# A change to a kernel

A Trainium2 kernel in raw Bass. Each change is traced through the code before it is run; then its result is given, and at the end why.

## The inputs

From the reference program:

~~~python
kernel_name = 'mk_sandwich_d1_jaxref_r8_afa092'
_drawn_inputs = setup_inputs
def setup_inputs(seed: int=0):
    np.random.seed(seed)
    _w = jnp.asarray
    def _L0_attn_setup():
        import jax, jax.numpy as jnp
        import numpy as np
        B, S, E, H = (4, 512, 128, 16)
        D = E // H
        def _phi(x):
            return jax.nn.elu(x) + 1.0
        key = jax.random.key(seed)
        k1, k2, k3 = jax.random.split(key, 3)
        x = jax.random.normal(k1, (B, S, E), dtype=jnp.float32)
        W_qkv = jax.random.normal(k2, (E, 3 * E), dtype=jnp.float32) * E ** (-0.5)
        b_qkv = jnp.zeros((3 * E,), dtype=jnp.float32)
        W_proj = jax.random.normal(k3, (E, E), dtype=jnp.float32) * E ** (-0.5)
        b_proj = jnp.zeros((E,), dtype=jnp.float32)
        return {'x': x, 'W_qkv': W_qkv, 'b_qkv': b_qkv, 'W_proj': W_proj, 'b_proj': b_proj}
    _L0_attn_in = _L0_attn_setup()
    def _L0_ffn_setup():
        import jax, jax.numpy as jnp
        import numpy as np
        EPS = 1e-05
        LN_EPS = 1e-05
        NUM_EXPERTS = 8
        TOP_K = 2
        HIDDEN = 128
        INTER = 256
        def _swiglu(x, wg, wu, wd):
            return jax.nn.silu(x @ wg) * (x @ wu) @ wd
        key = jax.random.key(seed)
        ks = jax.random.split(key, 10)
        B, S, H, I, E = (8, 512, HIDDEN, INTER, NUM_EXPERTS)
        std_h = 1.0 / np.sqrt(H)
        std_i = 1.0 / np.sqrt(I)
        return {'x': jax.random.normal(ks[0], (B, S, H), dtype=jnp.float32), 'ln_scale': jnp.ones((H,), dtype=jnp.float32), 'ln_bias': jnp.zeros((H,), dtype=jnp.float32), 'gate_w': jax.random.normal(ks[1], (E, H), dtype=jnp.float32) * 0.01, 'Wg': jax.random.normal(ks[2], (E, H, I), dtype=jnp.float32) * std_h, 'Wu': jax.random.normal(ks[3], (E, H, I), dtype=jnp.float32) * std_h, 'Wd': jax.random.normal(ks[4], (E, I, H), dtype=jnp.float32) * std_i, 'sWg': jax.random.normal(ks[5], (H, I), dtype=jnp.float32) * std_h, 'sWu': jax.random.normal(ks[6], (H, I), dtype=jnp.float32) * std_h, 'sWd': jax.random.normal(ks[7], (I, H), dtype=jnp.float32) * std_i}
    _L0_ffn_in = _L0_ffn_setup()
    _d = {'L0_attn_x': _L0_attn_in['x'], 'L0_attn_W_qkv': _L0_attn_in['W_qkv'], 'L0_attn_b_qkv': _L0_attn_in['b_qkv'], 'L0_attn_W_proj': _L0_attn_in['W_proj'], 'L0_attn_b_proj': _L0_attn_in['b_proj'], 'L0_ffn_ln_scale': _L0_ffn_in['ln_scale'], 'L0_ffn_ln_bias': _L0_ffn_in['ln_bias'], 'L0_ffn_gate_w': _L0_ffn_in['gate_w'], 'L0_ffn_Wg': _L0_ffn_in['Wg'], 'L0_ffn_Wu': _L0_ffn_in['Wu'], 'L0_ffn_Wd': _L0_ffn_in['Wd'], 'L0_ffn_sWg': _L0_ffn_in['sWg'], 'L0_ffn_sWu': _L0_ffn_in['sWu'], 'L0_ffn_sWd': _L0_ffn_in['sWd']}
    _x0 = _d['L0_attn_x']
    _d['L0_attn_x'] = jax.random.normal(jax.random.fold_in(jax.random.key(seed), 1), (8, 1024, 128), dtype=_x0.dtype)
    del _x0
    return _d
def setup_inputs(seed=0):
    import zlib
    import numpy as np
    out = dict(_drawn_inputs(seed))
    spreads = {'L0_attn_b_qkv': (0.0, 0.1),
     'L0_attn_b_proj': (0.0, 0.1),
     'L0_ffn_ln_scale': (1.0, 0.2),
     'L0_ffn_ln_bias': (0.0, 0.1)}
    factors = {}
    for name, (base, spread) in spreads.items():
        noise = np.random.default_rng([zlib.crc32(name.encode()), seed]).standard_normal(out[name].shape)
        drawn = base * np.exp(spread * noise) if base else spread * noise
        out[name] = jnp.asarray(drawn.astype(out[name].dtype))
    for name, factor in factors.items():
        out[name] = (out[name] * factor).astype(out[name].dtype)
    return out
~~~

## The kernel

This version passes the check below. Parts that the changes do not touch are left out, as marked.

~~~python
import concourse.bass as bass
from concourse import mybir
from contextlib import ExitStack
import math
P = 128
E = 128
B, S = 8, 1024
NT = S // P
HEADS, D = 16, 8
INTER = 256
IC = INTER // P
NE = 8
# ... lines 13 to 25 left out
C_GROUPS = ((0, 1, 8), (1, 2, 8), (3, 2, 8), (5, 2, 6), (7, 1, 4))
C_HELD = 3
QU = 8
GROUPS = UNITS // QU
HALF = QU // 2
HALVES = UNITS // HALF
YB = 4
FIRST = 5
WINDOW = 2
N1 = 32
N2 = UNITS - N1
J1 = N1 // QU
SEG = 3 * NE
FIRST_DONE = 48
SECOND_DONE = 64
LN_EPS = 1e-5
EPS = 1e-5
SHIFT = 17
WARM = 24
# ... lines 45 to 62 stand in the diff
LOGITS_AT = 18
COUNT_AT = 24
X_AHEAD = 3
SLOTS7_FROM = 5
MAIN_FROM = 5
ROUTER_FROM = 18
WEIGHTS_FROM = 21
SLOTS_FROM = 22
TABLE_FROM = 24
U_AFTER = 12
UT_AFTER = (14, 16)
EXP_AFTER = {4: SEVENTH, 20: B - 1}
SCATTER_AFTER = (4, 20)
MID = 8
PADS_AFTER = 27
TABLE1_AT = tuple(range(1, 36, 2))
C_LOAD_AT = (51, 53, 55, 57, 59)
# ... lines 80 to 89 left out
def program(nc, x, w_qkv, b_qkv, w_proj, b_proj, ln_scale, ln_bias, gate_w, wg, wu, wd, swg, swu, swd, out):
# ... lines 91 to 100 left out
    with ctx:
        def sb(name, shape, dt=f32):
            return ctx.enter_context(nc.sbuf_tensor(name, shape, dt))
# ... lines 104 to 116 left out
        head_mask = sb("head_mask", [P, HEADS])
# ... lines 118 to 126 left out
        ln_bi = sb("ln_bi", [P, 1])
        ln_bi_w = sb("ln_bi_w", [P, P])
        minus1 = sb("minus1", [P, 1])
        warm = sb("warm", [P, 1])
        rank_of = sb("rank_of", [P, NE])
        region = sb("region", [P, NE])
        tok2 = sb("tok2", [P, B * NT])
        powers = sb("powers", [P, QU])
        lower8 = sb("lower8", [P, NE, NE])
        unit_no = sb("unit_no", [P, UNITS])
        pad_rows = sb("pad_rows", [P, TILES * NE, ROW])
        keep = sb("keep", [P, B, KEEP])
        gu_stage = keep[:, B - 2:B, 0:NE // 2 * 2 * INTER]
        u_rows_ = sb("u_rows", [P, 2, NT, ROW])
        u_row = [u_rows_[:, i, :, :] for i in range(2)]
        slot_i = [sb(f"slot_i{i}", [P, 2 * NT], i32) for i in range(2)]
        spare_rows = keep[:, 4:6, :].rearrange("p b n -> p (b n)")[:, 0:TILES * NE * ROW].rearrange("p (e n) -> p e n", n=ROW)
# ... lines 144 to 150 stand in the diff
        kvm = sb("kvm", [P, E + HEADS])
        att = sb("att", [P, NT, E])
        eps_z = sb("eps_z", [P, 2, HEADS], bf16)
        zr = sb("zr", [P, 2, 2, HEADS])
        nb_r = [sb(f"nb_r{i}", [P, 2 * NT]) for i in range(2)]
        uT = sb("uT", [P, S])
        st_a = sb("st_a", [P, NT, 6])
        st_r = [sb(f"st_r{i}", [P, 2 * NT, 6]) for i in range(2)]
        sum_a, gap_a, mean_a = (sb(f"{i}_a", [P, NT]) for i in ("sum", "gap", "mean"))
        sum_r, gap_r, mean_r, var_r = (sb(f"{i}_r", [P, 2 * NT]) for i in ("sum", "gap", "mean", "var"))
        ve_a, nt_a, r_a = (sb(f"{i}_a", [P, NT]) for i in ("ve", "nt", "r"))
        ve_r, nt_r = sb("ve_r", [P, 3 * NT]), sb("nt_r", [P, 3 * NT])
        r_r = [sb(f"r_r{i}", [P, 3 * NT]) for i in range(2)]
        r_4 = sb("r_4", [P, NT])
        ve = sb("ve", [P, 2 * NT])
        nt_ = sb("nt_", [P, 2 * NT])
        lg = sb("lg", [P, NT, NE])
# ... lines 168 to 189 left out
        yb = [pk, pqT[:, :].rearrange("p (t n) -> p t n", n=E),
# ... lines 191 to 204 left out
        through = sb("through", [P, 1 + NE])
# ... lines 206 to 233 left out
        bank_p = [pb("bank_p0"), pb("bank_p1")]
        bank_g = [pb("bank_g0"), pb("bank_g1")]
        bank_h = [pb("bank_h0"), pb("bank_h1")]
        ring = [bank_g[0], bank_h[0], bank_g[1], bank_h[1]]
# ... lines 238 to 245 left out
        setup_ps = sem("setup_ps")
# ... lines 247 to 252 left out
        xnT_sb, q_exp, kv_exp, uT_sb, r_done = sem("xnT_sb"), sem("q_exp"), sem("kv_exp"), sem("uT_sb"), sem("r_done")
        xbT_sb = sem("xbT_sb")
        ssilu, sy_sb = sem("ssilu"), sem("sy_sb")
# ... lines 256 to 263 left out
        att_sb, pq_sb, pk_sb, kvm_sb = sem("att_sb"), sem("pq_sb"), sem("pk_sb"), sem("kvm_sb")
# ... lines 265 to 267 left out
        shid_sb = sem("shid_sb")
# ... lines 269 to 273 left out
        y_out = [[sem(f"y_out{i}_{t}") for t in range(TILES)] for i in range(YB)]
# ... lines 275 to 279 left out
        def of(b, n, k=0):
            return b * n + k
        def is_int(b):
            return isinstance(b, int)
        def w_unit(i):
            return wgu[0][:, i % WSLOTS, :]
        def pair(b):
            places = [wgu[1][:, i * NE // 2:(i + 1) * NE // 2, :].rearrange("p e n -> p (e n)") for i in range(2)]
            places += [pad_rows[:, :, :].rearrange("p e n -> p (e n)")[:, 0:2 * NT * E], u_rows_[:, :, :, :].rearrange("p a t n -> p (a t n)")[:, 0:2 * NT * E]]
            return places[b % SLOTS_C].rearrange("p (t c n) -> p t c n", c=2, n=E)
        def late(b):
            return is_int(b) and b >= B - LATE
        def uT_at(b):
            return xnT if is_int(b) and b == B - 1 else uT
        def kept(b, a, z):
            return keep[:, ds(b, 1), a:z].rearrange("p b n -> p (b n)")
        def schedule(step):
            for s in range(B):
# ... lines 298 to 303 stand in the diff
            return bank_h[n % 2]
        def has(b):
            return not is_int(b) or 0 <= b < B
        block = ctx.enter_context(nc.Block())
        @block.sync
        def _(sp):
            def load_x(b):
                if b >= 2:
                    sp.wait_ge(x_loaded[b % 2], 16 * (b // 2))
                sp.dma_start(kept(b, 0, NT * E), x_v[b, :, :]).then_inc(x_loaded[b % 2], 16)
            load_x(0)
            sp.dma_start(wqkv[:, :], w_qkv).then_inc(w_loaded, 16)
            for i in range(3):
                sp.dma_start(bias3[i:i + 1, :], b_qkv.rearrange("(a n) -> a n", a=1)).then_inc(w_loaded, 16)
            sp.dma_start(gate_t[:, :], gate_w.rearrange("e f -> f e"), allow_slow_non_contiguous=True).then_inc(w_loaded, 16)
            sp.dma_start(ln_sc[:, :], ln_scale.rearrange("(f a) -> f a", a=1)).then_inc(w_loaded, 16)
            sp.dma_start(ln_bi[:, :], ln_bias.rearrange("(f a) -> f a", a=1)).then_inc(w_loaded, 16)
# ... lines 321 to 326 left out
            for h in range(2):
                e = slice(h * NE // 2, (h + 1) * NE // 2)
                stage = gu_stage[:, h, :].rearrange("p (e n) -> p e n", e=NE // 2)
                sp.dma_start(stage[:, :, 0:INTER], wg[e, :, :].rearrange("e p n -> p e n")).then_inc(ew_loaded, 16)
                sp.dma_start(stage[:, :, INTER:2 * INTER], wu[e, :, :].rearrange("e p n -> p e n")).then_inc(ew_loaded, 16)
# ... lines 332 to 416 left out
        def _(pool):
# ... lines 418 to 453 left out
            link(g.affine_select(out=head_mask[:, :], in_=head_mask[:, :], compare_op=ALU.is_ge, fill=0.0, base=0, pattern=[[-D, HEADS]], channel_multiplier=1))
            pool.wait_ge(setup, n[0])
            g.affine_select(out=head_mask[:, :], in_=head_mask[:, :], compare_op=ALU.is_ge, fill=0.0, base=D - 1, pattern=[[D, HEADS]], channel_multiplier=-1).then_inc(consts, 1)
# ... lines 457 to 477 left out
                    at = TILES * k + t
                    g.indirect_dma_start(routed_dram, bass.IndirectOffsetOnAxis(ap=yi[:, h % (2 * YB), at:at + 1], axis=0), yb[h % YB][:, at, :], None).then_inc(y_out[h % YB][t], 16)
            for k in range(SEVENTH):
                scatter(k, k % 2)
            for n in range(SCATTER_AFTER[0]):
                scatter_y(n)
            scatter(SEVENTH, SEVENTH % 2)
            for n in range(*SCATTER_AFTER):
                scatter_y(n)
            scatter(B - 1, (B - 1) % 2)
            for n in range(SCATTER_AFTER[1], UNITS):
                scatter_y(n)
        @block.tensor
        def _(pe):
            mm = nc.tensor.matmul
            pe.wait_ge(consts, 1)
            def gate_sums():
# ... lines 495 to 512 stand in the diff
                for i in range(2):
                    if f == 0 and i == 1:
                        pe.wait_ge(xn_dve, 1)
                    if has(f - 2):
                        if i == 0:
                            pe.wait_ge(uT_sb, of(f, 2, -2))
                        else:
                            pe.wait_ge(rank_read, f - 1)
                    elif has(f - 1):
                        if i == 0:
                            pe.wait_ge(kvm_sb, f)
                        else:
                            pe.wait_ge(xnT_sb, 2 * f)
                    for t in range(4 * i, 4 * i + 4):
                        last = nc.tensor.transpose(bank_t[i][:, (t % 4) * P:(t % 4 + 1) * P], xn[:, t, 0:E], ident[:, :])
                    last.then_inc(xnT_ps, 1)
            def queries(f):
                for i in range(2):
                    pe.wait_ge(xnT_sb, of(f, 2, i + 1))
                    if not is_int(f) or f > 0:
                        pe.wait_ge(att_sb, of(f, 4, i - 1))
                    if f == 0:
                        mm(bank_p[i][:, :], wqkv[:, 0:E], xnT[:, i * 512:(i + 1) * 512], start=True, stop=False)
                        pe.wait_ge(bias_set, 1)
                        mm(bank_p[i][:, :], bias_bf[:, 0:E], ones_bf[:, :], start=False, stop=True).then_inc(q_ps, 1)
                    else:
# ... lines 539 to 555 stand in the diff
                    last = mm(bank_t[0][:, 0:E + 1], pk[:, t, :], v1[:, t, 0:E + 1], start=t == 0, stop=t == NT - 1)
                last.then_inc(sum_ps, 1)
            def shared(m, par, stage, tiles=range(4)):
                half = 1 if stage in (3, 5, 6) else 0
                H = m * 2 + half
                k = par * 2 + half
                first = is_int(m) and m == 0 and half == 0
                def gate_up(c, which):
                    bank = ring[(k + 2 * c + which) % 4]
                    last = mm(bank[:, :], swgu[:, which * INTER + c * P:which * INTER + (c + 1) * P], uT_at(m)[:, half * 512:(half + 1) * 512], start=True, stop=True)
                    last.then_inc(sup_ps if which else sgate_ps, 1)
                if first and stage == 0:
                    pe.wait_ge(setup_ps, 3)
                if stage in (0, 3):
                    pe.wait_ge(uT_sb, of(m, 2, half + 1))
                    if half:
                        pe.wait_ge(shid_sb, of(m, 4, 1))
                    gate_up(0, 0)
                if stage in (1, 3):
                    if half:
# ... lines 576 to 582 stand in the diff
                if stage in (4, 6):
                    pe.wait_ge(shid_sb, of(m, 4, 2 * half + 2))
                    for t in tiles:
                        for c in range(IC):
                            last = mm(ring[k % 4][:, t * P:(t + 1) * P], hid_s[:, half, c, t * P:(t + 1) * P], swdn[:, c * E:(c + 1) * E], start=c == 0, stop=c == IC - 1)
                    if t == 3:
                        last.then_inc(sy_ps, 1)
            def transpose_u(k, par, uses):
                for i in uses:
                    pe.wait_ge(u_act if i else u_dve, of(k, 1, 1))
                    if i == 1 and has(k + 1):
                        pe.wait_ge(kvm_sb, of(k, 1, 2))
                    if i == 1 and k == B - 1:
                        pe.wait_ge(uT_sb, 2 * k + 1)
                    for t in range(4 * i, 4 * i + 4):
                        last = nc.tensor.transpose(u_bank(k, i)[:, (t % 4) * P:(t % 4 + 1) * P], u_row[par][:, t, 0:E], ident[:, :])
                    last.then_inc(uT_ps, 1)
            def logits(k):
                for t in range(NT):
                    if t % 4 == 0:
                        pe.wait_ge(uT_sb, of(k, 2, t // 4 + 1))
                    last = mm(bank_t[1][:, t * NE:(t + 1) * NE], uT_at(k)[:, t * P:(t + 1) * P], gate_c[:, :], start=True, stop=True)
                last.then_inc(logit_ps, 1)
            def ranks(m):
                pe.wait_ge(oh_ready, of(m, 1, 1))
                o = bank_t[1]
                if m in (FIRST, B - 1):
                    mm(o[:, 128:128 + NE], ones_bf[:, 0:P], total_bf[:, :], start=True, stop=True)
                oh = oh_bf[:, :, :].rearrange("p t e -> p (t e)")
                mm(o[:, 64:128], tri[:, :], oh, start=True, stop=False)
                for s in range(1, NT):
                    mm(o[:, 64 + s * NE:128], ones_bf[:, 0:P], oh[:, 0:(NT - s) * NE], start=False, stop=False)
                mm(o[:, 64:128], ones_bf[:, 0:P], total_bf[:, :].unsqueeze(1).to_broadcast([P, NT, NE]), start=False, stop=True).then_inc(rank_ps, 1)
# ... lines 616 to 634 stand in the diff
                    if has(m) and stage == RANK_AT and m < SEVENTH:
# ... lines 636 to 641 stand in the diff
                for stage in range(STAGES):
                    shared(m, m % 2, stage)
            def last_batch(n):
                m = B - 1
                if n in T_AT:
                    transpose_u(m, m % 2, [T_AT.index(n)])
                if n == LOGITS_AT:
                    pe.wait_ge(uT_sb, 2 * B)
                    logits(m)
                if n in RANKS_OF:
                    ranks(RANKS_OF[n])
                if n == COUNT_AT:
                    pe.wait_ge(oh_ready, B + 1)
                    mm(bank_t[1][:, 128:128 + NE], ones_bf[:, 0:P], total_bf[:, :], start=True, stop=True).then_inc(cnt_ps, 1)
            for _ in range(WARM):
                mm(bank_h[1][:, 0:P], ident[:, :], ident[:, :], start=True, stop=True)
            transpose_xn(0)
# ... lines 659 to 664 stand in the diff
            pack_reg = pe.alloc_register("pack")
            def load_pack(j):
                pe.reg_load(pack_reg, unit_pack[0:1, ds(j, 1)])
            def group_experts():
                at = {i: 3 * (i if i >= 0 else QU + 2 + i) for i in range(-2, QU)}
                number = pe.snap(pack_reg, min_val=0, max_val=(1 << 3 * (QU + 2)) - 1)
                return {i: ((number >> at[i]) & (NE - 1)).with_bounds(min_val=0, max_val=NE - 1) for i in at}
            def transpose_x(x_bank_, i, j):
                k = i % QU
                pe.wait_ge(xb_in[k], (j + i // QU) * 16 + 16)
                for t in range(TILES):
                    last = nc.tensor.transpose(x_bank_[:, t * P:(t + 1) * P], xb[k // HALF][:, TILES * (k % HALF) + t, 0:E], ident[:, :])
                last.then_inc(xbT_ps, 1)
            def gate_up(j, n_, i, first):
                pe.wait_ge(w_in[i % WSLOTS], j * (16 * QU // WSLOTS) + 16 * (i // WSLOTS) + 16)
                for bank, which, done, read in ((bank_g, 0, gate_ps, silu), (bank_p, 1, up_ps, hid_sb)):
                    if not first or i >= 2:
                        pe.wait_ge(read, n_ - 1)
                    for c in range(IC):
                        last = mm(bank[i % 2][:, c * W:(c + 1) * W], w_unit(i)[:, which * INTER + c * P:which * INTER + (c + 1) * P], xbT[:, i % XDEEP, :], start=True, stop=True)
                    last.then_inc(done, 1)
            def down(n_, i, e, first):
                if not first:
                    pe.wait_ge(y_sb, TILES * n_ - TILES)
                bank = bank_h[i % 2]
                for t in range(TILES):
                    for c in range(IC):
                        last = mm(bank[:, t * E:(t + 1) * E], hid[:, i % XDEEP, c * W + t * P:c * W + (t + 1) * P],
# ... lines 693 to 716 left out
            pe.wait_ge(sy_sb, 2 * (B - LATE))
            pe.wait_ge(att_sb, 4 * B)
# ... lines 719 to 723 left out
            for j in range(J1):
                e = group(j, True, j * QU in (0, MID), j == J1 - 1)
                if (j + 1) * QU == MID:
# ... lines 727 to 730 left out
                    pe.wait_ge(sy_sb, 2 * (B - 1))
# ... lines 732 to 741 left out
            pe.wait_ge(sy_sb, 2 * B)
            group(J1, False, True, False)
            with pe.Fori(J1 + 1, GROUPS - 1) as j:
                group(j, False, False, False)
            e = group(GROUPS - 1, False, False, True)
            drain(GROUPS - 1, e)
        @block.scalar
        def _(act):
            A = nc.scalar.activation
            def xnT_of(f):
                for i in range(2):
                    act.wait_ge(xnT_ps, of(f, 2, i + 1))
                    A(xnT[:, i * 512:(i + 1) * 512], bank_t[i][:, :], ACT.Copy).then_inc(xnT_sb, 1)
            def exps_q(f):
                for i in range(2):
                    act.wait_ge(q_ps, of(f, 2, i + 1))
                    A(q_e[:, i, :], bank_p[i][:, :], ACT.Exp, bias=minus1[:, 0:1]).then_inc(q_exp, 1)
# ... lines 759 to 767 stand in the diff
            def u_of(k, par):
                act.wait_ge(norm_done, of(k, 1, 3))
                for t in range(NT // 2, NT):
                    ins = A(u_row[par][:, t, 0:E], kept(k, t * E, (t + 1) * E), ACT.Identity, bias=nb_r[par][:, t:t + 1], scale=r_r[par][:, NT + t:NT + t + 1])
                ins.then_inc(u_act, 1)
            def xn_of(f, par, tiles):
                act.wait_ge(norm_done, of(f, 1, 1))
                for t in tiles:
                    ins = A(xn[:, t, 0:E], kept(f, t * E, (t + 1) * E), ACT.Identity, bias=nb_r[par][:, NT + t:NT + t + 1], scale=r_r[par][:, 2 * NT + t:2 * NT + t + 1])
                if t == (NT - 1 if f else NT // 2 - 1):
                    ins.then_inc(xn_act, 1)
            def router_exp(m):
                act.wait_ge(r_ready, of(m, 1, 1))
                A(r_exp[:, :, :], r_in[:, :, :], ACT.Exp).then_inc(r_done, 1)
            def uT_of(k, i):
                if i:
                    A(u_row[k % 2][:, :, E], tok2[:, k * NT:(k + 1) * NT], ACT.Copy)
                act.wait_ge(uT_ps, of(k, 2, i + 1))
                A(uT_at(k)[:, i * 512:(i + 1) * 512], u_bank(k, i)[:, :], ACT.Copy).then_inc(uT_sb, 1)
# ... lines 787 to 796 stand in the diff
                    uT_of(k, 0)
                own = has(k) and not late(k)
                for stage in range(STAGES):
                    if has(s + 1) and stage == XNT_AT:
                        xnT_of(s + 1)
                    if own and stage < STAGES - 1:
                        shared(k, 1 - par, stage)
                    if has(k) and stage == 1:
                        uT_of(k, 1)
                    if has(s + 1) and stage in XN_TILES:
                        xn_of(s + 1, 1 - par, XN_TILES[stage])
                    if own and stage == EXP_AT:
                        router_exp(k)
            def shared(m, par, stage):
                half = 1 if stage in (3, 5, 6) else 0
                k = par * 2 + half
                if stage in (0, 2, 3, 5):
                    c = 1 if stage in (2, 5) else 0
                    act.wait_ge(sgate_ps, of(m, 4, 2 * half + c + 1))
                    if not (is_int(m) and m == 0 and half == 0):
                        act.wait_ge(shid_sb, of(m, 4, 2 * half + c - 1))
                    A(act_s[:, c, :], ring[(k + 2 * c) % 4][:, :], ACT.Silu).then_inc(ssilu, 1)
                if stage in (4, 6):
                    act.wait_ge(sy_ps, of(m, 2, half + 1))
                    A(kept(m, (NT + 4 * half) * E, (NT + 4 * half + 4) * E), ring[k % 4][:, :], ACT.Copy).then_inc(sy_sb, 1)
            def late_stages(m):
                for stage in range(STAGES):
                    shared(m, m % 2, stage)
# ... lines 825 to 834 left out
            A(warm[:, :], minus1[:, 0:1], ACT.Exp)
            n_zero = TILES * NE * ROW
            for rows in (spare_rows, pad_rows[:, :, :]):
                A(rows.rearrange("p e n -> p (e n)"), minus1[:, 0:1].to_broadcast([P, n_zero]), ACT.Copy, scale=0.0).then_inc(zero_rows, 1)
# ... lines 839 to 841 left out
            def x_of(n):
                act.wait_ge(xbT_ps, n + 1)
                A(xbT[:, n % XDEEP, :], x_bank(n)[:, 0:W], ACT.Copy).then_inc(xbT_sb, 1)
            def y_of(n):
                h, k = n // HALF, n % HALF
                act.wait_ge(y_ps, n + 1)
                if k == 0:
# ... lines 849 to 851 left out
                    else:
                        act.wait_ge((sum_ps, attn_ps, setup_ps, x1_done)[h], (B, 4 * B, 3, B)[h])
                for t in range(TILES):
                    at = TILES * k + t
                    A(yb[h % YB][:, at, :], y_bank(n)[:, t * E:(t + 1) * E], ACT.Copy, scale=yw[:, h % (2 * YB), at:at + 1]).then_inc(y_sb, 1)
            def c_norm(g):
                first, batches, act_tiles = C_GROUPS[g]
                act.wait_ge(rc_ready, g + 1)
                for h in range(batches):
                    for t in range(act_tiles):
                        y = kept(first + h, (NT + t) * E, (NT + t + 1) * E)
                        at = slice(h * NT + t, h * NT + t + 1)
                        ins = A(y, y, ACT.Identity, bias=shift[:, g % 2, at], scale=r_c[:, g % 2, at])
# ... lines 865 to 867 left out
            def units(a, z):
                for n in range(a, a + X_AHEAD):
                    x_of(n)
                for n in range(a, z):
                    if n == MID:
# ... lines 873 to 876 left out
                        act.wait_ge(shid_sb, 4 * (B - 1))
# ... lines 878 to 883 left out
                    for g in early_norm:
                        if n >= C_NORM_FROM[g]:
                            for _ in range(C_NORM_STEP):
# ... lines 887 to 890 left out
            act.wait_ge(shid_sb, 4 * (B - LATE))
            act.wait_ge(pq_sb, 2 * B)
# ... lines 893 to 895 left out
            act.wait_ge(shid_sb, 4 * B)
            units(N1, UNITS)
            for g in range(len(C_GROUPS)):
                for _ in early_norm[g] if g in early_norm else c_norm(g):
                    pass
        @block.vector
        def _(dv):
            v = nc.vector
            base, n = [0], [0]
            def inc(ins):
                n[0] += 1
                ins.then_inc(dve, 1)
                return n[0]
            def wait(k=None):
                dv.wait_ge(dve, base[0] + (n[0] if k is None else k))
# ... lines 911 to 944 left out
            def moments(st, mean2, sums, gap, var, eps, k):
                wait(k)
                inc(v.scalar_tensor_tensor(out=sums, in0=st[:, :, 2], scalar=eps, in1=st[:, :, 5], op0=ALU.add, op1=ALU.add))
# ... lines 948 to 954 left out
                k = inc(v.scalar_tensor_tensor(out=var, in0=sums, scalar=1.0 / E, in1=gap, op0=ALU.mult, op1=ALU.add))
                yield
                wait(k)
            v.memset(minus1[:, :], -1.0).then_inc(minus_set, 1)
# ... lines 959 to 967 left out
            def weights_setup():
# ... lines 969 to 971 left out
                v.tensor_scalar(ln_bi_w[:, :], ones[:, :], ln_bi[:, 0:1], None, ALU.mult).then_inc(setup_ps, 1)
# ... lines 973 to 978 left out
                    wait(c)
                    c = inc(v.scalar_tensor_tensor(out=bias_acc[0:3, :], in0=bias_part[0:3, :], scalar=ident[0:3, i:i + 1], in1=bias_acc[0:3, :], op0=ALU.mult, op1=ALU.add))
                    yield
                    if i < 2:
                        c = inc(v.tensor_tensor(bias3[0:3, :], bias3[0:3, :], bias_part[0:3, :], ALU.subtract))
                        yield
                wait(c)
                v.tensor_copy(bias_bf[0:3, :], bias_acc[0:3, :]).then_inc(bias_set, 1)
                dv.wait_ge(setup_ps, 2)
                v.tensor_copy(gate_b[:, :], bank_h[0][:, NE:2 * NE])
                v.scalar_tensor_tensor(out=gate_c[:, :], in0=bank_h[0][:, 0:NE], scalar=-1.0 / E, in1=gate_s[:, :], op0=ALU.mult, op1=ALU.add).then_inc(setup_ps, 1)
                yield
            def phi(f):
                for i in range(2):
                    dv.wait_ge(q_exp, of(f, 2, i + 1))
                    v.scalar_tensor_tensor(out=pqT[:, i * 512:(i + 1) * 512], in0=q_e[:, i, :], scalar=1.0, in1=bank_p[i][:, :],
                                           op0=ALU.min, op1=ALU.max).then_inc(pq_sb, 1)
# ... lines 996 to 1003 stand in the diff
                v.tensor_tensor(kvm[:, 0:E].rearrange("p (h m) -> p h m", m=D), bank_t[0][:, 0:E].rearrange("p (h m) -> p h m", m=D),
                                head_mask[:, :].unsqueeze(2).to_broadcast([P, HEADS, D]), ALU.mult)
                v.tensor_scalar(kvm[:, E:E + HEADS], head_mask[:, :], bank_t[0][:, E:E + 1], None, ALU.mult).then_inc(kvm_sb, 1)
                yield
            def hidden(n):
                dv.wait_ge(silu, n + 1)
                dv.wait_ge(up_ps, n + 1)
                v.tensor_tensor(hid[:, n % XDEEP, :], act_g[n % XDEEP], bank_p[n % 2][:, :], ALU.mult).then_inc(hid_sb, 1)
            def products(m, par):
                for half in range(2):
                    for c in range(2):
                        count = of(m, 4, 2 * half + c + 1)
                        dv.wait_ge(ssilu, count)
                        dv.wait_ge(sup_ps, count)
                        if not (is_int(m) and m == 0):
                            dv.wait_ge(sy_ps, of(m, 2, half - 1))
                        v.tensor_tensor(hid_s[:, half, c, :], act_s[:, c, :], ring[(par * 2 + half + 2 * c + 1) % 4][:, :], ALU.mult).then_inc(shid_sb, 1)
                        yield
# ... lines 1022 to 1028 stand in the diff
                    for h in range(2):
                        last = v.tensor_tensor(att[:, 2 * i + h, :].rearrange("p (h m) -> p h m", m=D), a[:, h, 0:E].rearrange("p (h m) -> p h m", m=D),
                                               zr[:, i % 2, h, :].unsqueeze(2).to_broadcast([P, HEADS, D]), ALU.mult)
                    last.then_inc(att_sb, 1)
                    yield
                dv.wait_ge(att_sb, of(f, 4, 4))
            def residual(k, par):
                x1 = kept(k, 0, NT * E).rearrange("p (t n) -> p t n", n=E)
                for t in range(NT):
                    last = v.scalar_tensor_tensor(out=x1[:, t, :], in0=att[:, t, :], scalar=r_a[:, t:t + 1], in1=kept(k, t * E, (t + 1) * E), op0=ALU.mult, op1=ALU.add)
                    if t < NT - 1:
                        yield
                last.then_inc(x1_done, 1)
                v.scalar_tensor_tensor(out=kept(k, 2 * NT * E, KEEP), in0=mean_a[:, :], scalar=-0.5, in1=r_a[:, :], op0=ALU.mult, op1=ALU.mult)
                yield
                dv.wait_ge(x1_done, of(k, 1, 1))
                dv.sem_inc(dve_passed, 1)
                yield from tile_stats(lambda t: x1[:, t, :], lambda t: st_r[par][:, t, :])
# ... lines 1047 to 1051 left out
            def norms(k, g, par):
                a, z = (0 if k is not None else NT), (2 * NT if g is not None else NT)
                yield from moments(st_r[par][:, a:z, :], mean_r[:, a:z], sum_r[:, a:z], gap_r[:, a:z], var_r[:, a:z], 0.0, n[0])
                c = inc(v.tensor_scalar(ve_r[:, NT + a:NT + z], var_r[:, a:z], LN_EPS, None, ALU.add))
                if k is not None:
                    c = inc(v.tensor_scalar(ve_r[:, 0:NT], var_r[:, 0:NT], 1.0 + LN_EPS, LN_EPS * LN_EPS, ALU.mult, ALU.add))
                yield
                wait(c)
                at = slice(a if k is not None else NT + a, NT + z)
                yield from rsqrt(r_r[par][:, at], ve_r[:, at], nt_r[:, at])
                if is_int(k) and k == 1:
                    dv.wait_ge(spare_in, 16)
                    dv.wait_ge(w_out, 32)
                if k is not None and (not is_int(k) or k >= 2):
                    for lane in lane_out:
                        dv.wait_ge(lane, 16 * (2 * NT // LANES) * (k - 1))
                    dv.sem_inc(dve_passed, 1)
# ... lines 1069 to 1078 stand in the diff
                    last = v.tensor_scalar(u_row[par][:, t, 0:E], kept(k, t * E, (t + 1) * E), r_r[par][:, NT + t:NT + t + 1], nb_r[par][:, t:t + 1], ALU.mult, ALU.add)
                    if t < NT // 2 - 1:
# ... lines 1081 to 1086 stand in the diff
                yield from rsqrt(r_a[:, :], ve_a[:, :], nt_a[:, :])
            def bc(a):
                return a.unsqueeze(2).to_broadcast([P, NT, NE])
            def per_e(a):
                return a.unsqueeze(1).to_broadcast([P, NT, NE])
            total_at = [0]
            def router(m, par):
                dv.wait_ge(logit_ps, of(m, 1, 1))
                c = inc(v.tensor_tensor(lg[:, :, :], bank_t[1][:, 0:NT * NE].rearrange("p (t e) -> p t e", e=NE), bc(r_4[:, :]), ALU.mult))
                yield
                wait(c)
                v.tensor_tensor(lg[:, :, :], lg[:, :, :], per_e(gate_b[:, :]), ALU.add).then_inc(logit_read, 1)
                yield
                dv.wait_ge(logit_read, of(m, 1, 1))
                c = inc(v.tensor_reduce(m1[:, :], lg[:, :, :], AX.X, ALU.max))
                yield
                wait(c)
# ... lines 1104 to 1179 left out
            def main(s, par):
                if has(s - 1):
                    yield from residual(s - 1, 1 - par)
                    yield from norms(s - 1, s + 1 if has(s + 1) else None, 1 - par)
                    yield from u_rows(s - 1, 1 - par)
                if has(s):
# ... lines 1186 to 1309 left out
            def closing(m, tail):
                yield from slots(m, m % 2)
                for _ in tail:
# ... lines 1313 to 1319 left out
            def some(strand, count):
                for _ in range(count):
# ... lines 1322 to 1324 left out
            def step(s, par):
                phis = phi_1 if s == 1 else phi(s) if has(s) else nothing()
                side = [(phis, PHI_1_AT if s == 1 else PHI_AT),
                        (x_first(1, 1) if is_int(s) and s == 0 else x_stats(s + 2, par) if has(s + 2) else nothing(), X_STATS_AT),
                        (weights(s - 2, par) if has(s - 2) and not late(s - 2) else nothing(), WEIGHTS_AT),
                        (router(s - 1, 1 - par) if has(s - 1) else nothing(), ROUTER_AT),
                        (slots(s - 1, 1 - par) if has(s - 1) and s <= SEVENTH else nothing(), SLOTS_AT),
                        (products(s - 1, 1 - par) if has(s - 1) and not late(s - 1) else nothing(), PRODUCTS_AT),
                        (table1() if s == FIRST + 2 else nothing(), TABLE1_AT)]
                if is_int(s) and s == 0:
                    for _ in side[0][0]:
                        for _ in range(FIRST_XNORM):
                            next(side[1][0], None)
                for i, _ in enumerate(main(s, par)):
# ... lines 1339 to 1344 left out
                assert s <= SEVENTH or not any(next(strand, None) for strand, _ in side)
                for strand, _ in side:
                    for _ in strand:
                        pass
            for _ in x_first(0, 0):
                pass
            dv.wait_ge(norm_done, 1)
            for t in range(NT // 2, NT):
                last = v.tensor_scalar(xn[:, t, 0:E], kept(0, t * E, (t + 1) * E), r_r[0][:, 2 * NT + t:2 * NT + t + 1], nb_r[0][:, NT + t:NT + t + 1], ALU.mult, ALU.add)
            last.then_inc(xn_dve, 1)
            for _ in weights_setup():
                pass
            for s in range(B - 1):
                for _ in step(s, s % 2):
                    pass
            seventh = step(B - 1, (B - 1) % 2)
            for i in seventh:
                if i == SPLIT_STEP - 1:
# ... lines 1363 to 1384 left out
            def unit(n):
                if n % HALF == 0:
                    for _ in tails(n // HALF):
                        pass
                hidden(n)
            def c_sums(g):
                first, batches, _ = C_GROUPS[g]
# ... lines 1392 to 1404 left out
            def c_scale(g):
                first, batches, _ = C_GROUPS[g]
# ... lines 1407 to 1426 left out
            def c_add(g, k):
                first, batches, _ = C_GROUPS[g]
# ... lines 1429 to 1436 left out
            def last_stage():
                yield from c_sums(0)
                for g in range(C_HELD):
                    sums = c_sums(g + 1) if g + 1 < C_HELD else iter(())
                    adds = c_add(0, n[0]) if g == C_HELD - 1 else iter(())
                    for i, _ in enumerate(c_scale(g)):
                        next(sums, None)
# ... lines 1444 to 1446 left out
                    for strand in (adds, sums):
                        for _ in strand:
                            yield
                yield True
                sums = c_sums(C_HELD)
                for i, _ in enumerate(sums):
# ... lines 1453 to 1455 left out
                for g in range(C_HELD, len(C_GROUPS)):
                    sums = c_sums(g + 1) if g < last_g else iter(())
                    for _ in c_scale(g):
                        next(sums, None)
# ... lines 1460 to 1462 left out
                    yield from sums
# ... lines 1464 to 1480 left out
            for n_ in range(N1):
                unit(n_)
                strand(n_)
                if n_ == MID - 1:
                    dv.wait_ge(y_ps, MID)
                    for _ in products(B - 2, B % 2):
# ... lines 1487 to 1490 left out
            for _ in products(B - 1, (B - 1) % 2):
# ... lines 1492 to 1495 left out
            for n_ in range(N1, UNITS):
                unit(n_)
                for _ in range(C_STRAND):
                    if n_ >= C_FROM and not held:
                        held = next(rest)
            for _ in rest:
# ... lines 1502 to 1519 left out
~~~

## The check

Each version is built for the chip and then run in the instruction-level simulator with its race detector on. The run must end, and the outputs must be finite and agree with the reference within bounds. A version can fail by a data race, a semaphore race, a deadlock, NaN or inf, wrong values, a read of memory that it has not written, or a refusal by the build. The simulator fills memory that was never written with NaN and refuses most reads of bytes that still belong to an earlier tile. The race detector takes semaphore waits and drains, with what follows from them, as order. Queue order serves between TensorE's matmuls and transposes, except in the row-tile case below; on another engine it does not order a compute instruction's write after an earlier compute instruction's read, whatever the distance. It also counts as data races, when nothing orders them, two engines on one PSUM bank and 32-partition quadrant, reads included; two matmuls from different row tiles of one tiling mode into one bank and quadrant; and two Pool instructions in which different Q7 cores both read or both write the same 16 partitions, the cores being counted from each operand's start partition. A wait on an engine's compute instruction covers its earlier compute instructions. Most reads of SBUF or PSUM bytes last written under another tensor's name are refused, padding included.

## Change 1, to the kernel above

~~~diff
--- before.py
+++ after.py
@@ -45,18 +45,19 @@
 PHI_NEXT_AT = (20, 23)
 PHI_1_AT = (5, 9, 13, 16, 20)
 THIRD = 0.375
-X_STATS_AT = (16, 17, 18, 19, 21, 22, 24, 25)
-PHI_AT = (15, 17, 20, 23, 25, 26, 29)
-WEIGHTS_AT = (17, 19, 22, 23, 24, 25, 27)
-ROUTER_AT = tuple(range(43, 59))
-PRODUCTS_AT = (40, 47, 58, 66)
-SLOTS_AT = (59, 60, 61, 62)
+U_REST = 4
+X_STATS_AT = (18, 19, 21, 23, 32, 33, 34, 35)
+PHI_AT = (13, 16, 20, 22, 24, 26, 31)
+WEIGHTS_AT = (3, 4, 5, 6, 7)
+ROUTER_AT = tuple(range(47, 63))
+PRODUCTS_AT = (44, 51, 62, 70)
+SLOTS_AT = (63, 64, 65, 66)
 RANK_AT = 4
 FIRST_XNORM = 4
 STAGES = 7
 LATE = 2
 STRAND = 6
-SPLIT_STEP = 41
+SPLIT_STEP = 45
 SEVENTH = B - 2
 RANKS_OF = {5: SEVENTH, 21: B - 1}
 T_AT = (14, 16)
@@ -144,7 +145,7 @@
         xn = sb("xn", [P, NT, ROW])
         xnT = sb("xnT", [P, S])
         q_e = sb("q_e", [P, 2, 512])
-        k_e = sb("k_e", [P, 2, 2, E])
+        k_e = sb("k_e", [P, 4, 2, E])
         pqT = sb("pqT", [P, S])
         pk = sb("pk", [P, NT, E])
         v1 = sb("v1", [P, NT, ROW])
@@ -298,6 +299,10 @@
                 step(s, s % 2)
         def u_bank(k, i):
             return bank_t[1 if is_int(k) and k == B - 1 else 1 - i]
+        def kv_bank(f, i):
+            return ring[(2 * (f % 2) + 2 + i) % 4] if i < 3 else bank_p[0]
+        def attn_bank(s, i):
+            return bank_p[i] if i < 2 else ring[(2 * (s % 2) + 2 + i) % 4]
         def x_bank(n):
             return bank_t[0 if n < N1 else n % 2]
         def y_bank(n):
@@ -495,18 +500,20 @@
                 pe.wait_ge(setup_ps, 1)
                 mm(bank_h[0][:, 0:NE], ones[:, :], gate_s[:, :], start=True, stop=True)
                 mm(bank_h[0][:, NE:2 * NE], ln_bi_w[:, :], gate_t[:, :], start=True, stop=True).then_inc(setup_ps, 1)
-            def attn(k, uses):
-                pe.wait_ge(kvm_sb, of(k, 1, 1))
-                pe.wait_ge(pq_sb, of(k, 2, 2))
-                for i in uses:
-                    if i < 2:
-                        pe.wait_ge(pk_sb, of(k, 4, 4))
-                    else:
-                        pe.wait_ge(att_sb, of(k, 4, i - 1))
+            def attn(k):
+                pe.wait_ge(kvm_sb, k + 1)
+                pe.wait_ge(pq_sb, 2 * k + 2)
+                pe.wait_ge(pk_sb, 4 * k + 4)
+                for i in range(4):
+                    bank = attn_bank(k, i)
+                    if k == 0 and i == 3:
+                        pe.wait_ge(setup_ps, 3)
+                    if i == 3 and has(k - 2):
+                        pe.wait_ge(sy_sb, 2 * (k - 1))
                     for h in range(2):
                         t = 2 * i + h
-                        mm(bank_p[i % 2][:, 256 * h:256 * h + E + HEADS], pqT[:, t * P:(t + 1) * P], kvm[:, :], start=h == 0, stop=False)
-                    sums = bank_p[i % 2][:, :].rearrange("p (h n) -> p h n", h=2)[:, :, E:E + HEADS]
+                        mm(bank[:, 256 * h:256 * h + E + HEADS], pqT[:, t * P:(t + 1) * P], kvm[:, :], start=h == 0, stop=False)
+                    sums = bank[:, :].rearrange("p (h n) -> p h n", h=2)[:, :, E:E + HEADS]
                     mm(sums, ones_bf[:, 0:P], eps_z[:, :, :], start=False, stop=True).then_inc(attn_ps, 1)
             def transpose_xn(f):
                 pe.wait_ge(xn_act, of(f, 1, 1))
@@ -539,17 +546,20 @@
                         mm(bank_p[i][:, :], bias_bf[:, 0:E], ones_bf[:, :], start=True, stop=False)
                         mm(bank_p[i][:, :], wqkv[:, 0:E], xnT[:, i * 512:(i + 1) * 512], start=False, stop=True).then_inc(q_ps, 1)
             def keys_values(f):
+                if f == 1:
+                    pe.wait_ge(setup_ps, 3)
+                if has(f - 2):
+                    pe.wait_ge(shid_sb, 4 * (f - 1))
                 for i in range(4):
-                    if i < 2:
-                        pe.wait_ge(pq_sb, of(f, 2, i + 1))
-                    else:
-                        pe.wait_ge(pk_sb, of(f, 4, i - 1))
+                    if i == 3:
+                        pe.wait_ge(pq_sb, 2 * f + 1)
                     for h in range(2):
                         t = 2 * i + h
-                        o = bank_p[i % 2][:, 256 * h:256 * h + 256]
+                        o = kv_bank(f, i)[:, 256 * h:256 * h + 256]
                         mm(o, ones_bf[:, 0:P], bias_bf[:, E:3 * E], start=True, stop=False)
                         last = mm(o, xnT[:, t * P:(t + 1) * P], wqkv[:, E:3 * E], start=False, stop=True)
                     last.then_inc(kv_ps, 1)
+            def key_sums(f):
                 for t in range(NT):
                     if t % 2 == 0:
                         pe.wait_ge(pk_sb, of(f, 4, t // 2 + 1))
@@ -576,7 +586,11 @@
                         pe.wait_ge(ssilu, of(m, 4, 2))
                     gate_up(0, 1)
                 if stage in (2, 5):
+                    if stage == 2 and not late(m):
+                        pe.wait_ge(att_sb, of(m, 4, 7))
                     gate_up(1, 0)
+                    if stage == 2 and not late(m):
+                        pe.wait_ge(att_sb, of(m, 4, 8))
                     if not first:
                         pe.wait_ge(sy_sb, of(m, 2, half))
                     gate_up(1, 1)
@@ -616,19 +630,17 @@
             def step(s, par):
                 m = s - 1
                 if has(s):
-                    keys_values(s)
+                    key_sums(s)
                 if has(m):
                     transpose_u(m, 1 - par, range(1))
                 if has(s):
-                    attn(s, range(2))
+                    attn(s)
                 own = has(m) and not late(m)
                 for stage in range(STAGES):
                     if has(s + 1) and stage == XNT_AT:
                         transpose_xn(s + 1)
                     if own:
                         shared(m, 1 - par, stage, range(2) if stage == STAGES - 1 else range(4))
-                    if stage < 2 and has(s):
-                        attn(s, range(stage + 2, stage + 3))
                     if stage == 1 and has(m):
                         transpose_u(m, 1 - par, range(1, 2))
                         logits(m)
@@ -636,6 +648,7 @@
                         ranks(m)
                     if has(s + 1) and stage == Q_AT:
                         queries(s + 1)
+                        keys_values(s + 1)
                     if own and stage == STAGES - 1:
                         shared(m, 1 - par, stage, range(2, 4))
             def late_stages(m):
@@ -659,6 +672,7 @@
             pe.wait_ge(w_loaded, 16 * 7)
             queries(0)
             gate_sums()
+            keys_values(0)
             pe.wait_ge(sw_loaded, 16 * 3)
             schedule(step)
             pe.wait_ge(table_ready, 1)
@@ -759,9 +773,9 @@
             def exps_kv(f):
                 for i in range(4):
                     act.wait_ge(kv_ps, of(f, 4, i + 1))
-                    o = bank_p[i % 2][:, :].rearrange("p (h n) -> p h n", h=2)
+                    o = kv_bank(f, i)[:, :].rearrange("p (h n) -> p h n", h=2)
                     A(v1[:, 2 * i:2 * i + 2, 0:E], o[:, :, E:2 * E], ACT.Copy)
-                    A(k_e[:, i % 2, :, :], o[:, :, 0:E], ACT.Exp, bias=minus1[:, 0:1]).then_inc(kv_exp, 1)
+                    A(k_e[:, i, :, :], o[:, :, 0:E], ACT.Exp, bias=minus1[:, 0:1]).then_inc(kv_exp, 1)
             def silu_of(n):
                 act.wait_ge(gate_ps, n + 1)
                 A(act_g[n % XDEEP], bank_g[n % 2][:, :], ACT.Silu).then_inc(silu, 1)
@@ -787,10 +801,9 @@
             def step(s, par):
                 if has(s):
                     exps_q(s)
+                    exps_kv(s)
                 if has(s - 2) and not late(s - 2):
                     shared(s - 2, par, STAGES - 1)
-                if has(s):
-                    exps_kv(s)
                 k = s - 1
                 if has(k):
                     u_of(k, 1 - par)
@@ -996,8 +1009,8 @@
                     yield
                 for i in range(4):
                     dv.wait_ge(kv_exp, of(f, 4, i + 1))
-                    v.scalar_tensor_tensor(out=pk[:, 2 * i:2 * i + 2, :], in0=k_e[:, i % 2, :, :], scalar=1.0,
-                                           in1=bank_p[i % 2][:, :].rearrange("p (h n) -> p h n", h=2)[:, :, 0:E],
+                    v.scalar_tensor_tensor(out=pk[:, 2 * i:2 * i + 2, :], in0=k_e[:, i, :, :], scalar=1.0,
+                                           in1=kv_bank(f, i)[:, :].rearrange("p (h n) -> p h n", h=2)[:, :, 0:E],
                                            op0=ALU.min, op1=ALU.max).then_inc(pk_sb, 1)
                     yield
                 dv.wait_ge(sum_ps, of(f, 1, 1))
@@ -1022,7 +1035,7 @@
             def attention(f):
                 for i in range(4):
                     dv.wait_ge(attn_ps, of(f, 4, i + 1))
-                    a = bank_p[i % 2][:, :].rearrange("p (h n) -> p h n", h=2)
+                    a = attn_bank(f, i)[:, :].rearrange("p (h n) -> p h n", h=2)
                     c = inc(v.reciprocal(zr[:, i % 2, :, :], a[:, :, E:E + HEADS]))
                     yield
                     wait(c)
@@ -1069,10 +1082,6 @@
                 v.scalar_tensor_tensor(out=nb_r[par][:, a:z], in0=mean_r[:, a:z], scalar=-0.5, in1=r_r[par][:, NT + a:NT + z], op0=ALU.mult, op1=ALU.mult).then_inc(norm_done, 1)
                 yield
             def u_rows(k, par):
-                c = inc(v.tensor_tensor(r_4[:, :], ve_r[:, NT:2 * NT], r_r[par][:, NT:2 * NT], ALU.mult))
-                yield
-                wait(c)
-                inc(v.tensor_tensor(r_4[:, :], r_4[:, :], r_r[par][:, 0:NT], ALU.mult))
                 dv.wait_ge(norm_done, of(k, 1, 3))
                 dv.sem_inc(dve_passed, 1)
                 for t in range(NT // 2):
@@ -1081,6 +1090,12 @@
                         yield
                 last.then_inc(u_dve, 1)
                 yield
+                c = inc(v.tensor_tensor(r_4[:, :], ve_r[:, NT:2 * NT], r_r[par][:, NT:2 * NT], ALU.mult))
+                yield
+                wait(c)
+                inc(v.tensor_tensor(r_4[:, :], r_4[:, :], r_r[par][:, 0:NT], ALU.mult))
+                for _ in range(U_REST):
+                    yield
             def att_norm(f):
                 k = yield from tile_stats(lambda t: att[:, t, :], lambda t: st_a[:, t, :])
                 yield from moments(st_a[:, :, :], mean_a[:, :], sum_a[:, :], gap_a[:, :], ve_a[:, :], E * LN_EPS, k)
~~~

### Trace

1. Hunks in order.
   - Constants: new `U_REST`; strand tables and `SPLIT_STEP` shift, with products and router moving by +4.
   - `k_e` grows from 2 to 4 slots.
   - New `kv_bank` and `attn_bank` spread PSUM use over `ring` and `bank_p`.
   - `attn` runs as one piece, with waits on `setup_ps` and `sy_sb`.
   - `keys_values(f)` moves behind `queries(f)`; its sums become `key_sums`.
   - `shared` stage 2 gains two `att_sb` waits.
   - Step order changes on PE and ACT.
   - ACT and DVE operands follow the new banks.
   - `u_rows` computes `r_4` after the rows, then yields four times.

2. Banks. `ring` = g0, h0, g1, h1.
   - kv, even f: g1, h1, g0, p0. Odd f: g0, h0, g1, p0.
   - attn, even s: p0, p1, g0, h0. Odd s: p0, p1, g1, h1.
   - shared, even m, half 0: gate g0, up h0, gate g1, up h1, down g0. Half 1: h0, g1, h1, g0, down h0.
   - shared, odd m: the same rotated by two, with half 1 down in h1.

3. Start, f = 0. `keys_values(0)` writes g1, h1, g0 and p0. The gate sums lie in h0, which it does not touch. The warm-up matmuls in h1 are TensorE too, so queue order serves. p0 is guarded by `pq_sb` 1. `phi(0)` runs right after `weights_setup`, whose `setup_ps` 2 comes from `gate_sums`, ahead of `keys_values(0)`. No cycle. `attn(0)` i = 3 writes h0 after `setup_ps` 3, DVE's last read there.

4. f = 1, issued in step 0. The banks are g0, h0, g1, p0. attn(0) used g0 and h0; `queries(1)` waits `att_sb` 3 and 4, so both reads are done. g1 held kv(0), released by `pk_sb` 4 inside `attn(0)`. p0 waits `pq_sb` 3. Clean.

5. Middle trip, f = 4 in step 3, m = 2. `shid_sb` 12 covers all four products of batch 2, and each product waits its silu, so ACT and DVE reads of gate/up banks are complete. The half 0 down of m = 2 is in g0, and kv(4) i = 2 writes g0. Is ACT's copy finished? Stage 5 waits `sy_sb` of(2,2,1) = 5 before its own write to g0, so yes. The half 1 down is in h0, which kv(4) avoids, even with tiles 2..3 issued after it. Batch 3's attention in g1 and h1 is covered by `att_sb` 15 and 16 in `queries(4)`.

6. Step 4 then runs attn(4): g0 after `pk_sb` 20, h0 after `sy_sb` 2*(4-1) = 6, exactly batch 2's half 1 copy. shared(3) starts in g1 and h1, which held kv(4) i = 0, 1, already released by `pk_sb` 20. Its second gate is g0 after `att_sb` 4*3+7 = 19, the second up h0 after 20. These match attention i = 2 and 3. Odd s mirrors this.

7. Last step, s = 7. m = 6 is late, so no shared stage follows attn(7) in g1 and h1. The later phase waits `sy_sb` 12 and `att_sb` 32 before its groups, releasing h1, g1 and the p banks.

8. Can PE and ACT block each other? PE stands in kv(f) i = 3 for `pq_sb` 2f+1, while the last half of down(f-2) waits behind it. ACT's new order runs `exps_q(f)`, `exps_kv(f)`, then the sy copy. DVE delivers `pq_sb` at index 13 of step f from `q_exp` alone; residual(f-1) needs finished attention. Nothing printed before it needs the late sy. The body of `weights`, now at indices 3..7, is left out.

9. Does kv(f)'s `shid_sb` 4(f-1) hold PE ahead of stages the products need? It needs stage 5 issued first. `Q_AT` is left out; stage 6 being split around the query block fits a value of 6. The deciding constant is unseen.

10. Is the new stage 2 wait a cycle with DVE's product at index 51? Let a be the first attention yield in the old numbering. Old product 0 at 40 needed PE past attn i = 2, which needed the first `att_sb`, issued before yield a+1; so a+1 ≤ 40. `u_rows` yielded 5 and now yields 3+1+1+4 = 9, so attention starts at a+4 ≤ 43 and the fourth `att_sb` is issued before yield a+11 ≤ 50. Product 1 at 51 lies after it. Product 0 at 44 needs only stages 0 and 1, which have no attention wait. The router at 47 needs logits in stage 1, likewise free.

11. Is kvm ready before attention begins? Phi ends at 31. In the old code it ended at 29, before a, hence a ≥ 30 and the new start is at least 34. For s = 1 `PHI_1_AT` ends at 20. Good.

12. `r_4`: the second multiply now follows `u_dve`, so `logit_ps` no longer proves it through the transposes. The router reads `r_4` on the same engine, where order alone is insufficient: the Trainium skill's VectorE page says the DRAIN does not make such a read safe. Attention closes it: `wait(c)` after the first reciprocal waits for a `dve` count above the multiply's, at index at most 44, before 47. For batch 7 no attention follows, but main may start from unit 5, has about 37 items and ends near unit 8. Units after that increment `hid_sb`, which PE waits on before logits at 18. Ordered.

13. Reused SBUF. ACT writes `v1` after `kv_ps` of f, whose matmuls follow `key_sums(f-1)` on PE; MATMULs complete in program order. DVE writes `pk` after `kv_exp`, by the same chain. `k_e[i]` for f is rewritten after `kv_ps`, and PE had waited `pk_sb` 4f in `attn(f-1)`. `xnT` is overwritten by `xnT_of(f)` only after `xnT_ps` from transposes queued behind kv(f-1). `q_e` and `pqT` keep their q_ps chain.

14. Accumulation. In attn, h = 0 clears the bank and h = 1 then overwrites cleared columns; both receive the eps matmul. In kv each half finishes before the next start. Banks are whole and PSUM operands are legal, one per DVE instruction. `k_e` adds 512 elements per partition; the total cannot be formed.

15. Weighing. The riskiest new access is attn i = 3 in the bank of the previous down copy, closed by `pe.wait_ge(sy_sb, 2 * (k - 1))`. The remaining doubt is in the unseen `weights` body at its earlier indices and the space sum. The printed lines show every hand-over closed, so the forecast is that the version passes.

Verdict before the run: it passes the check (chance of passing: 77 in 100).

### Result

The version passed the check. It also gave the right result on a Trainium2 chip.

## Why change 1 passed

A near version failed with a data race:

~~~text
RaceCondition: Single-core race (core 0)
WRITE(k_e) without proper synchronization with prior op READ(k_e) which is DVE instruction #59, but this WRITE is only synchronized with DVE instructions through #46.
Prior Instruction I-7730 : DVE TensorScalarPtr wait:S[kv_exp]>=1 out=[dt.float32@pk_set:[[1024, 128], [1, 256]]] in=[dt.float32@k_e_set:[[512, 128], [1, 256]], 1, dt.float32@bank_g1_set:[[512, 128], [256, 2], [1, 128]]] op0=AluOpType.min reverse0=False op1=AluOpType.max reverse1=False apply_transpose=False is_tensor_scalar_addr=False is_scalar_tensor_tensor=True is_tensor_tensor_scan=False negate_second_output=False  update:S[pk_sb]++1
[cut]
~~~

From that version to this one:

~~~diff
--- before.py
+++ after.py
@@ -146,5 +146,5 @@
         xnT = sb("xnT", [P, S])
         q_e = sb("q_e", [P, 2, 512])
-        k_e = sb("k_e", [P, 2, 2, E])
+        k_e = sb("k_e", [P, 4, 2, E])
         pqT = sb("pqT", [P, S])
         pk = sb("pk", [P, NT, E])
@@ -776,5 +776,5 @@
                     o = kv_bank(f, i)[:, :].rearrange("p (h n) -> p h n", h=2)
                     A(v1[:, 2 * i:2 * i + 2, 0:E], o[:, :, E:2 * E], ACT.Copy)
-                    A(k_e[:, i % 2, :, :], o[:, :, 0:E], ACT.Exp, bias=minus1[:, 0:1]).then_inc(kv_exp, 1)
+                    A(k_e[:, i, :, :], o[:, :, 0:E], ACT.Exp, bias=minus1[:, 0:1]).then_inc(kv_exp, 1)
             def silu_of(n):
                 act.wait_ge(gate_ps, n + 1)
@@ -1010,5 +1010,5 @@
                 for i in range(4):
                     dv.wait_ge(kv_exp, of(f, 4, i + 1))
-                    v.scalar_tensor_tensor(out=pk[:, 2 * i:2 * i + 2, :], in0=k_e[:, i % 2, :, :], scalar=1.0,
+                    v.scalar_tensor_tensor(out=pk[:, 2 * i:2 * i + 2, :], in0=k_e[:, i, :, :], scalar=1.0,
                                            in1=kv_bank(f, i)[:, :].rearrange("p (h n) -> p h n", h=2)[:, :, 0:E],
                                            op0=ALU.min, op1=ALU.max).then_inc(pk_sb, 1)
~~~

The change drops the two `pk_sb` waits from `keys_values`: for i = 2 and 3 it used to run `pe.wait_ge(pk_sb, of(f, 4, i - 1))`. With two `k_e` slots, that wait kept `kv_ps`, and so ACT's next exponential, behind DVE's read of the same slot. Now, inside the loop over i, only i = 3 waits, and only on `pq_sb`, and the waits ahead of the loop are on `setup_ps` and `shid_sb`, so `kv_ps` no longer proves any read of `k_e` within the batch.

The near version kept `k_e[:, i % 2, :, :]`. Its message shows the DVE read with `kv_exp>=1` and `bank_g1`, which is batch 0, i = 0. The two-slot tensor has a row of 512 elements. In the printed code the next write of slot 0 is ACT's exponential for i = 2 of the same batch, which no wait orders after that read. Batch 1's write of the slot is covered by `pk_sb` 4.

Here `k_e = sb("k_e", [P, 4, 2, E])` with `A(k_e[:, i, :, :], ...)` gives each i its own slot. The next write of slot i comes in batch f, after its `kv_ps`. Before issuing those matmuls, PE has passed `pe.wait_ge(pk_sb, 4 * k + 4)` in `attn(f-1)`, that is `pk_sb` 4f, which covers all four reads of batch f-1. The deciding rule comes from the check: semaphore waits give order, and here no chain of waits led from the read to the write.

The trace in hindsight. The forecast was right. Step 13 decided it: `k_e[i]` is rewritten for batch f only after PE waited `pk_sb` 4f, since 4(f-1)+4 = 4f. It did not spell out that the per-i `pk_sb` waits were removed, which makes four slots necessary within a batch. Recounted: `kv_bank` and `attn_bank` for both parities, `sy_sb` 6, `att_sb` 19 and 20, nine yields in `u_rows`, and 512 added elements.

Steps 8 to 12 rest partly on left-out lines: the body of `weights`, `Q_AT`, the strand dispatch, and the item count of the last main strand, which is a guess. The result settles the space doubt and the deadlock doubts for this build.

To carry over. When producer matmuls lose their per-iteration waits on a consumer, recheck every SBUF buffer rotated by `i % 2` under those waits. Each needs a slot per iteration, or another wait covering the read before the slot is rewritten.
